# A change to a kernel

A Trainium2 kernel in raw Bass. Each change is traced through the code before it is run; then its result is given, and at the end why.

## The inputs

From the reference program:

~~~python
kernel_name = 'mk_perceiver_d1_seqx_r8_d2a0ea'
~~~

The reference program's inputs, by name, type and shape:

~~~text
x: float32 [128, 32, 128]
ctx_768: float32 [128, 257, 96]
L0_xattn_Wq: float32 [128, 1024]
L0_xattn_Wk: float32 [96, 1024]
L0_xattn_Wv: float32 [96, 1024]
L0_xattn_Wo: float32 [1024, 128]
L0_xattn_bo: float32 [128]
L0_attn_mix_k: float32 [1, 1, 128]
L0_attn_mix_v: float32 [1, 1, 128]
L0_attn_mix_r: float32 [1, 1, 128]
L0_attn_W_key: float32 [128, 128]
L0_attn_W_value: float32 [128, 128]
L0_attn_W_receptance: float32 [128, 128]
L0_attn_W_output: float32 [128, 128]
L0_attn_time_decay: float32 [16]
L0_attn_time_first: float32 [16]
L0_ffn_Wr: float32 [8, 128]
L0_ffn_br: float32 [8]
L0_ffn_W1: float32 [8, 512, 128]
L0_ffn_b1: float32 [8, 512]
L0_ffn_W2: float32 [8, 128, 512]
L0_ffn_b2: float32 [8, 128]
~~~

## The kernel

This version passes the check below. Parts that the changes do not touch are left out, as marked.

~~~python
from contextlib import ExitStack
import concourse.bass as bass
from concourse import mybir
ALU = mybir.AluOpType
ACT = mybir.ActivationFunctionType
AX = mybir.AxisListType
F32 = mybir.dt.float32
F16 = mybir.dt.float16
I32 = mybir.dt.int32
U32 = mybir.dt.uint32
P = 128
EPS = 1e-5
FMAX = 3.4028234663852886e38
def wait(eng, sem, value):
    if isinstance(value, int) and value <= 0:
        return
    eng.wait_ge(sem, value)
class Chain:
    def __init__(self, eng, sem):
        self.eng, self.sem, self.base, self.count = eng, sem, 0, 0
    def at(self, base):
        self.base, self.count = base, 0
    def link(self, ins):
        self.count += 1
        ins.then_inc(self.sem, 1)
        self.eng.wait_ge(self.sem, self.base + self.count)
    def mark(self, ins):
        self.count += 1
        ins.then_inc(self.sem, 1)
def perceiver_layer_kernel(nc, x, ctx, ctxT, WqT, WkT, WvT, Wo, bo, mixT, W4T, WrT, br, W1T, b1T_d, W2T, b2, out):
    B, N, C = x.shape
    _, M, CC = ctx.shape
    HD = WqT.shape[0]
    H = 16
    D = HD // H
    SCALE = float(D) ** -0.5
    TOK = B * N
    G = TOK // P
    GB = P // N
    QT = H * N // P
# ... lines 41 to 45 left out
    CH = 8
    CT = G // CH
    SEQ = CT * GB
    T = CT * P
    E = WrT.shape[1]
    FF = W1T.shape[2]
# ... lines 52 to 54 left out
    MG = 2
# ... lines 56 to 58 left out
    LR = R3 * QT
# ... lines 60 to 69 left out
    FR = 9
    NBLK = E * CAP + NT - CAP
    NBLK += -NBLK * TR % (2 * FR * P) // TR
# ... lines 73 to 79 stand in the diff
    def sem(name):
        return top.enter_context(nc.semaphore(name))
    with top:
        psum = top.enter_context(nc.psum_tensor("bank", [P, 8, 512], F32))
        bank = [psum[:, i, :] for i in range(8)]
        R = sb("R", [P, G, RW])
        X = R[:, :, 0:C]
        identf = sb("identf", [P, P])
# ... lines 88 to 91 left out
        std = sb("std", [P, G])
        rst = sb("rst", [P, G])
        tmpv = sb("tmpv", [P, G])
        varp = sb("varp", [P, G])
        xn = sb("xn", [P, 2, CT, C])
# ... lines 97 to 105 left out
        GQ = G // NQ
        consts = sb("consts", [P, 3, GQ])
# ... lines 108 to 147 left out
        s_var = sem("s_var")
        s_std = sem("s_std")
# ... lines 150 to 178 left out
        s_ql = sem("s_ql")
        s_S = sem("s_S")
        s_nmax = sem("s_nmax")
        s_exp = sem("s_exp")
# ... lines 183 to 190 left out
        s_Tl = sem("s_Tl")
        s_PV = sem("s_PV")
        s_Oh = sem("s_Oh")
        s_Ol = sem("s_Ol")
# ... lines 195 to 200 left out
        s_m = {n: sem("m_" + n) for n in ("w", "zero", "stat", "mv", "rs", "rs2", "xd", "xn", "xT", "xc", "k", "v", "r", "ek", "er", "er1", "sum",
# ... lines 202 to 204 left out
        s_w3r = [sem(f"s_w3r{h}") for h in range(4)]
        s_w3h = sem("s_w3h")
        s_w3l = sem("s_w3l")
        s_small = sem("s_small")
        s_rw = sem("s_rw")
        s_ftab = sem("s_ftab")
# ... lines 211 to 217 left out
        s_sorted = sem("s_sorted")
        s_route = sem("s_route")
        s_f = {n: sem("f_" + n) for n in ("xn", "xT", "xc", "lg", "rt")}
        s_xs = [sem(f"s_xs{u}") for u in range(4)]
        s_store = [sem(f"s_store{u}") for u in range(4)]
        s_t = {n: sem("t_" + n) for n in ("xn", "xT", "xh", "xl", "h", "hr", "hh", "hl", "y", "yb", "out")}
# ... lines 224 to 265 left out
        x3T = asb("x3T", [P, 2, T])
        wrT = asb("wrT", [P, E])
        brb = asb("brb", [P, E])
        lg = asb("lg", [P, G, E])
# ... lines 270 to 278 left out
        w1r = lsb("w1r", [P, E, FF])
        w2fr = lsb("w2fr", [P, E, FF])
        W1h = lsb("W1h", [P, E, FF], F16)
        W1l = lsb("W1l", [P, E, FF], F16)
        W2h = lsb("W2h", [P, E, FF], F16)
        W2l = lsb("W2l", [P, E, FF], F16)
# ... lines 285 to 333 left out
        def pe_scores(n, par, b, s4, tiles):
            wait(nc.tensor, s_cTh, n + 1)
            wait(nc.tensor, s_cT, n + 1)
            for t in tiles:
                wait(nc.tensor, s_exp, QT * n + 1 if t == 3 else QT * (n - 1) + (t or 3) + 1)
# ... lines 339 to 343 left out
        def pe_q(k, c, tok, b=3, free=None):
            wait(nc.tensor, s_ql, k if free is None else free)
# ... lines 346 to 351 left out
        def pe_pv_high(n, par, s8):
            wait(nc.tensor, s_Ol, n)
# ... lines 354 to 359 left out
        def pe_pv_low(n, par, s8, gp, b, pairs):
            wait(nc.tensor, s_Tl, n + 1)
# ... lines 362 to 364 left out
            if b == 0:
                wait(nc.tensor, s_z[gp], 16 * QT * pairs)
            for t in range(QT):
                last = nc.tensor.matmul(bank[6][0:CC, t * P:(t + 1) * P], Z[:, gp, b, t, :], L12[:, par, :],
                                        start=False, stop=(t == QT - 1))
            last.then_inc(s_PV, 1)
        def pe_y(n, part, par):
            wait(nc.tensor, s_res, n - 5)
            if n_static(n) == 5:
                wait(nc.tensor, s_abl, 8)
            for h in range(part * QT, part * QT + QT):
                for k, (o, w) in enumerate(((Oh, Bhi), (Oh, Blo), (Ol, Bhi))):
                    last = nc.tensor.matmul(bank[7][:, 512 - C:512], o[:, par, h, :], w[:, h, :],
                                            start=(h == part * QT and k == 0), stop=(h == part * QT + QT - 1 and k == 2))
            last.then_inc(s_y, 1)
        def pe_probsT(n, par, c):
            wait(nc.tensor, s_Tl, n)
            for t in range(QT):
                last = nc.tensor.transpose(bank[4 + c][:, t * P:(t + 1) * P], Pn[:, par, t, c * P:(c + 1) * P],
                                           identf[:, :])
            last.then_inc(s_T, 1)
        def n_static(n):
            return n if isinstance(n, int) else None
        def exists(n, last=B):
            return not isinstance(n, int) or 0 <= n < last
        def pe_step(it, j):
            n, g, jj, gp = where(it, j)
            if exists(n + 1):
                if (j + 1) % GB == 0:
                    wait(nc.tensor, s_ql, n + 5)
                pe_scores(n + 1, ((j + 1) // GB) % NP2, (j + 1) % GB, (j + 1) % 4, (0, 1, 2))
# ... lines 396 to 406 stand in the diff
                pe_scores(n + 1, ((j + 1) // GB) % NP2, (j + 1) % GB, (j + 1) % 4, (3,))
            if exists(n - 1):
                pe_pv_low(n - 1, (j - 1) % NP2, (j - 1) % NC8, ((j - 1) // GB) % NP2, (j - 1) % GB,
                          it + 1 + (j - 1) // NC8)
            if exists(n - 5):
# ... lines 412 to 421 stand in the diff
                wait(nc.tensor, s_elo, n + 1)
                wait(nc.tensor, s_L12, n)
                nc.tensor.transpose(bankh[7][:, 0:P], e12p[:, n_par(j), :], ident[:, :]).then_inc(s_left, 1)
            pe_mix(it, j, n)
# ... lines 426 to 431 stand in the diff
        UNIT = {4: 1, 6: 2, 8: 3, 10: 4, 12: 5, 14: 6, 21: 7}
        def pe_early(n):
            n = n_static(n)
            if n is not None and -1 <= n < 3:
                k = n + 1
                wait(nc.tensor, s_ql, n + 6)
                wait(nc.tensor, s_wvo, 32)
                for a in range(4):
                    lo, pair = (k % 2) * D, k // 2 * 4 + a
                    last = nc.tensor.matmul(bank[3][0:CC, a * C:(a + 1) * C], wvT[lo:lo + D, pair, :],
                                            wo_r[lo:lo + D, pair, :], start=True, stop=True)
                last.then_inc(s_ab, 1)
            if n in UNIT:
                wait(nc.tensor, s_ql, n + 6)
                wait(nc.tensor, s_xn1, UNIT[n] + 1)
                pe_norm_T(UNIT[n] % 2, 3, s_x1T)
        def act_early(n):
            n = n_static(n)
            if n is not None and -1 <= n < 3:
                k = n + 1
                wait(nc.scalar, s_ab, 5 + k)
                nc.scalar.activation(heads(Bhi, k), bank[3][0:CC, :].rearrange("p (a c) -> p a c", a=4), ACT.Copy)\
# ... lines 454 to 456 left out
            if n == 5:
                wait(nc.scalar, s_w2, 32)
                nc.scalar.activation(nlw[:, :], dcy, ACT.Exp).then_inc(s_texp, 1)
                wait(nc.scalar, s_m["zero"], 5)
# ... lines 461 to 464 left out
        def act_x1h(u):
            wait(nc.scalar, s_x1T, u + 1)
            nc.scalar.activation(x1h[:, T * u:T * (u + 1)], bank[3][:, :], ACT.Copy).then_inc(s_x1h, 1)
        def dve_x1l(u):
            wait(nc.vector, s_x1h, u + 1)
            nc.vector.tensor_tensor(x1l[:, T * u:T * (u + 1)], bank[3][:, :], x1h[:, T * u:T * (u + 1)],
                                    ALU.subtract).then_inc(s_x1l, 1)
# ... lines 472 to 487 left out
        def dve_early(n):
# ... lines 489 to 505 left out
            if n == 7:
                wait(nc.vector, s_texp, 2)
                nc.vector.reciprocal(iap[:, :], apw[:, :]).then_inc(s_tdve, 1)
# ... lines 509 to 514 left out
        def dve_early_end(n):
            n = n_static(n)
            if n is not None and -1 <= n < 3:
                k = n + 1
                wait(nc.vector, s_abh, 5 + k)
                nc.vector.tensor_tensor(heads(Blo, k), bank[3][0:CC, :].rearrange("p (a c) -> p a c", a=4),
                                        heads(Bhi, k), ALU.subtract).then_inc(s_abl, 1)
            if n in UNIT:
                dve_x1l(UNIT[n])
        def pool_rstd1(q):
# ... lines 525 to 529 left out
            nc.gpsimd.tensor_tensor(vep1, mv1[:, sl, 1], consts[:, 0, :], ALU.add).then_inc(s_ln1, 1)
            wait(nc.gpsimd, s_ln1, r + 1)
            nc.gpsimd.tensor_tensor(r0, vep1, consts[:, 1, :], ALU.pow).then_inc(s_ln1, 1)
            nc.gpsimd.tensor_tensor(hv, vep1, consts[:, 1, :], ALU.mult).then_inc(s_ln1, 1)
# ... lines 534 to 538 left out
            nc.gpsimd.tensor_tensor(cr, hv, consts[:, 2, :], ALU.add).then_inc(s_ln1, 1)
            wait(nc.gpsimd, s_ln1, r + 6)
            nc.gpsimd.tensor_tensor(rst1[:, sl], r0, cr, ALU.mult).then_inc(s_rst1, 1)
        def pool_bo(u):
            wait(nc.gpsimd, s_bob, 16)
            wait(nc.gpsimd, s_xn1, u + 1)
            xc = X[:, CT * u:CT * (u + 1), :]
            nc.gpsimd.tensor_tensor(xc, xc, bob[:, :].unsqueeze(1).broadcast_to([P, CT, C]), ALU.add).then_inc(s_bo, 1)
        def pool_early(n):
            n = n_static(n)
# ... lines 549 to 571 left out
        def pool_tables():
# ... lines 573 to 579 left out
                                    pattern=[[-HS, H], [0, HS]], channel_multiplier=1).then_inc(s_tab, 1)
            nc.gpsimd.wait_ge(s_tab, 4)
            nc.gpsimd.affine_select(out=bv, in_=bv, compare_op=ALU.is_ge, fill=0.0, base=HS - 1,
# ... lines 583 to 598 stand in the diff
                last = nc.tensor.matmul(bank[b][:, P + t * E:P + (t + 1) * E], x3T[:, i % 2, t * P:(t + 1) * P],
                                        wrT[:, :], start=True, stop=True)
            last.then_inc(s_f["rt"], 1)
        def act_unit_norm(i):
            wait(nc.scalar, s_f["xT"], i - 1)
            wait(nc.scalar, s_nmr, 1 + max(0, i - UA + 1))
            for t in range(CT):
                k = CT * i + t
# ... lines 607 to 617 stand in the diff
                                    bank[b][:, P:P + CT * E].rearrange("p (t e) -> p t e", e=E),
                                    brb[:, :].unsqueeze(1).broadcast_to([P, CT, E]), ALU.add)\
                .then_inc(s_f["lg"], 1)
        def pe_mix_free(it, j):
            prev = n_static(it)
            prev = None if prev is None else 8 * it + j - 1
            if prev is not None and -1 <= prev < 3:
                wait(nc.tensor, s_abl, 6 + prev)
            if prev in UNIT:
                wait(nc.tensor, s_x1l, UNIT[prev] + 1)
            if j == 0 and chunk(it, 4) is not None:
                wait(nc.tensor, s_m["res"], it - 3)
            if j == 1 and chunk(it, 2) is not None:
                wait(nc.tensor, s_m["xc"], it - 1)
            if j == 2 and chunk(it, 2) is not None:
                wait(nc.tensor, s_m["ek"], it - 1)
            if j == 3 and chunk(it, 2) is not None:
                wait(nc.tensor, s_m["esum"], it - 1)
            if j == 4 and chunk(it, 2) is not None:
                wait(nc.tensor, s_m["ekv"], it - 1)
            if j == 5 and chunk(it, 2) is not None:
                wait(nc.tensor, s_m["er"], it - 1)
            if j == 6 and chunk(it, 3) is not None:
                wait(nc.tensor, s_m["res"], it - 2)
        def pe_mix_bank(it, j, n):
            if exists(n + 5):
# ... lines 644 to 650 stand in the diff
                c = it - 2
                pe_mix_bank(it, j, n)
                wait(nc.tensor, s_m["xn"], c + 1)
                for t in range(MG):
                    last = nc.tensor.transpose(bank[3][:, t * P:(t + 1) * P], xn2[:, t, :], identf[:, :])
                last.then_inc(s_m["xT"], 1)
            if j == 1 and chunk(it, 2) is not None:
                c = it - 2
                pe_mix_bank(it, j, n)
                wait(nc.tensor, s_m["xc"], c + 1)
                if n_static(it) == 2:
# ... lines 662 to 692 left out
        def act_step(it, j):
            n, g, jj, gp = where(it, j)
            if exists(n - 1):
                wait(nc.scalar, s_PV, n - 2)
                for c in range(MC):
                    wait(nc.scalar, s_T, MC * (n - 1) + c + 1)
                    nc.scalar.activation(Th[:, n_par(j - 1), c, :], bank[4 + c][:, :], ACT.Copy).then_inc(s_Th, 1)
            for t in range(QT):
# ... lines 701 to 705 left out
                if exists(n + 1):
                    if t == 0:
                        wait(nc.scalar, s_elo, n)
                    wait(nc.scalar, s_nmax, (QT - 1) * (n + 1) + max(t, 1))
                    nc.scalar.activation(Pe[:, n_par(j + 1), t, :], bank[SB[t]][:, 0:M], ACT.Exp,
                                         bias=nmax[:, n_par(j + 1), t:t + 1],
# ... lines 712 to 719 stand in the diff
                wait(nc.scalar, s_PV, n)
                nc.scalar.activation(Oh[:, ((j - 1) // GB) % NP2, :, ((j - 1) % GB) * N:((j - 1) % GB + 1) * N],
# ... lines 722 to 731 stand in the diff
        def act_mix(it, j):
            if j == 0 and chunk(it, 2) is not None:
                c = it - 2
                wait(nc.scalar, s_m["k"], c)
                wait(nc.scalar, s_m["xm"], c)
                wait(nc.scalar, s_m["xT"], c + 1)
                nc.scalar.activation(xT33[:, :, 1:N + 1], time(bank[3][:, 0:MT]), ACT.Copy).then_inc(s_m["xc"], 1)
# ... lines 739 to 743 left out
            if j == 2 and chunk(it, 2) is not None:
# ... lines 745 to 748 left out
                nc.scalar.activation(esum[:, :], bank[3][:, 0:MT], ACT.Copy).then_inc(s_m["esum"], 1)
            if j == 4 and chunk(it, 2) is not None:
# ... lines 751 to 756 left out
                nc.scalar.activation(er1[:, :], er[:, :], ACT.Copy, bias=1.0).then_inc(s_m["er1"], 1)
        def q_view(buf, par, c):
            return buf[:, par, :, c * P:(c + 1) * P].rearrange("p b (h t) -> p h b t", h=QT)
        def act_q(k, par, c, b=3):
            wait(nc.scalar, s_q, k + 1)
            wait(nc.scalar, s_S, QT * (k - c) - QT * GB)
            nc.scalar.activation(q_view(qh, par, c), bank[b][0:CC, :].rearrange("p (h b t) -> p h b t", h=QT, b=GB),
                                 ACT.Copy).then_inc(s_qh, 1)
        def dve_q(k, par, c, b=3):
            wait(nc.vector, s_qh, k + 1)
            nc.vector.tensor_tensor(q_view(ql, par, c), bank[b][0:CC, :].rearrange("p (h b t) -> p h b t", h=QT, b=GB),
                                    q_view(qh, par, c), ALU.subtract).then_inc(s_ql, 1)
        def dve_step(it, j):
            n, g, jj, gp = where(it, j)
            if exists(n + 1):
                wait(nc.vector, s_S, QT * (n + 1) + 2)
                nc.vector.tensor_reduce(nmax[:, n_par(j + 1), 0:2], psum[:, 0:2, 0:M], AX.X, ALU.max, negate=True)\
                    .then_inc(s_nmax, 1)
            if exists(n - 1):
                wait(nc.vector, s_Th, MC * n)
                nc.vector.tensor_tensor(Tl[:, n_par(j - 1), :, :], psum[:, 4:4 + MC, :], Th[:, n_par(j - 1), :, :],
                                        ALU.subtract).then_inc(s_Tl, 1)
            for t in (2, 3):
# ... lines 780 to 783 left out
                if exists(n + 1):
                    wait(nc.vector, s_S, QT * (n + 1) + t + 1)
# ... lines 786 to 793 left out
            if exists(n + 1):
                wait(nc.vector, s_exp, QT * (n + 2))
                wait(nc.vector, s_pn, n)
                nc.vector.reciprocal(rsum[:, n_par(j + 1), :], sums[:, n_par(j + 1), :]).then_inc(s_rs, 1)
# ... lines 798 to 800 left out
            if exists(n):
                wait(nc.vector, s_left, n + 1)
                wait(nc.vector, s_PV, n - 1)
# ... lines 804 to 814 stand in the diff
                nc.vector.tensor_tensor(Ol[sl], bank[6][0:CC, :].rearrange("p (h t) -> p h t", h=H), Oh[sl],
# ... lines 816 to 824 stand in the diff
                wait(nc.vector, s_res, GB * (g - 1))
                wait(nc.vector, s_m["mv"], g - 3)
                wait(nc.vector, s_m["xd"], it - 1)
# ... lines 828 to 881 left out
        def dve_mix_c(it, j):
            if j == 1 and chunk(it, 3) is not None:
# ... lines 884 to 886 left out
                nc.vector.reciprocal(rec[:, :], denm[:, :]).then_inc(s_m["rec"], 1)
        def dve_mix_end(it, j):
            if j == 5 and chunk(it, 3) is not None:
                c = it - 3
                wait(nc.vector, s_m["y"], c + 1)
                xc = X[:, bass.ds(MG * c, MG), :]
                nc.vector.tensor_tensor(xc, xc, bank[3][:, 0:MT].rearrange("p (t c) -> p t c", t=MG), ALU.add)\
# ... lines 894 to 901 left out
        def pool_prep(n, s8, par, b):
            wait(nc.gpsimd, s_PV, n - 7)
            nc.gpsimd.tensor_tensor(chi[:, s8, :, :], raw[:, par, b, :, :],
                                    one[:, 0:1].unsqueeze(2).broadcast_to([P, MC, CC]), ALU.mult)\
                .then_inc(s_chi, 1)
            wait(nc.gpsimd, s_chi, n + 1)
            nc.gpsimd.tensor_tensor(clo[:, s8, :, :], raw[:, par, b, :, :], chi[:, s8, :, :], ALU.subtract)\
                .then_inc(s_clo, 1)
        def pool_cT(n, s4, par, b):
            wait(nc.gpsimd, s_cTh, n + 1)
            nc.gpsimd.tensor_tensor(cT[:, s4, 1, 0:M], rawT[:, par, b, :], cT[:, s4, 0, 0:M], ALU.subtract)\
                .then_inc(s_cT, 1)
        def pool_step(it, j):
            n, g, jj, gp = where(it, j)
            if exists(n + 1):
# ... lines 917 to 919 left out
                nc.gpsimd.tensor_tensor(Pn[:, par, :, :], Pe[:, par, :, :],
                                        rsum[:, par, :].unsqueeze(2).broadcast_to([P, QT, M]), ALU.mult)\
# ... lines 922 to 925 left out
                e12 = e12p[:, par, 0:LR].rearrange("p (r t) -> p r t", t=QT)
                nc.gpsimd.tensor_tensor(e12[:, 0:R3:2, :], lastcol.unsqueeze(1).broadcast_to([P, 2, QT]),
                                        one[:, 0:1].unsqueeze(2).broadcast_to([P, 2, QT]), ALU.mult).then_inc(s_ehi, 1)
                wait(nc.gpsimd, s_ehi, n + 2)
                nc.gpsimd.tensor_tensor(e12[:, 1, :], lastcol, e12[:, 0, :], ALU.subtract).then_inc(s_elo, 1)
            if exists(n + 4):
# ... lines 932 to 934 left out
                if (j + 4) % GB == 0:
                    wait(nc.gpsimd, s_ctxT[((j + 4) // GB) % NP2],
                         16 * (it + 1 + ((j + 4) // GB - ((j + 4) // GB) % NP2) // NP2))
# ... lines 938 to 943 stand in the diff
            mix_out(nc.gpsimd, it, j)
            mix_xm(nc.gpsimd, it, j)
            mix_states(nc.gpsimd, it, j)
        def pool_norm2(it, j):
            if j == 5 and chunk(it, 1) is not None:
# ... lines 949 to 952 left out
                nc.gpsimd.tensor_tensor(vep[:, :], mv[:, :, 1], consts[:, 0, 0:MG], ALU.add).then_inc(s_m["rs"], 1)
                wait(nc.gpsimd, s_m["rs"], r + 1)
                nc.gpsimd.tensor_tensor(rs0[:, :], vep[:, :], consts[:, 1, 0:MG], ALU.pow).then_inc(s_m["rs"], 1)
                nc.gpsimd.tensor_tensor(rsv[:, :], vep[:, :], consts[:, 1, 0:MG], ALU.mult).then_inc(s_m["rs"], 1)
# ... lines 957 to 961 left out
                nc.gpsimd.tensor_tensor(rsc[:, :], rsv[:, :], consts[:, 2, 0:MG], ALU.add).then_inc(s_m["rs"], 1)
                wait(nc.gpsimd, s_m["rs"], r + 6)
                wait(nc.gpsimd, s_m["xT"], c)
                nc.gpsimd.tensor_tensor(rst2[:, :], rs0[:, :], rsc[:, :], ALU.mult).then_inc(s_m["rs2"], 1)
            if j == 6 and chunk(it, 1) is not None:
                c = it - 1
                nc.gpsimd.tensor_tensor(xd[:, :, :], X[:, bass.ds(MG * c, MG), :],
                                        mv[:, :, 0:1].broadcast_to([P, MG, C]), ALU.subtract).then_inc(s_m["xd"], 1)
                wait(nc.gpsimd, s_m["rs2"], c + 1)
                wait(nc.gpsimd, s_m["xd"], c + 1)
                nc.gpsimd.tensor_tensor(xn2[:, :, :], xd[:, :, :], rst2[:, :].unsqueeze(2).broadcast_to([P, MG, C]),
                                        ALU.mult).then_inc(s_m["xn"], 1)
        def mix_dx(eng, it, j):
            if j == 0 and chunk(it, 2) is not None:
                c = it - 2
                wait(eng, s_m["xc"], c + 1)
                eng.tensor_tensor(time(dx[:, :]), xT33[:, :, 1:N + 1], xT33[:, :, 0:N], ALU.subtract)\
# ... lines 979 to 986 left out
        def mix_xm(eng, it, j):
            if j == 1 and chunk(it, 2) is not None:
# ... lines 989 to 992 left out
                eng.tensor_tensor(mdx[:, :, :], dx[:, :].unsqueeze(1).broadcast_to([P, 2, MT]),
                                        mix[:, 1:3].unsqueeze(2).broadcast_to([P, 2, MT]), ALU.mult).then_inc(s_m["mdx"], 1)
# ... lines 995 to 998 left out
        def mix_states(eng, it, j):
            if j == 2 and chunk(it, 2) is not None:
                c = it - 2
                wait(eng, s_m["cs"], 4 * c)
                wait(eng, s_m["esum"], c + 1)
                eng.tensor_tensor(time(fab[:, 1, :]), time(esum[:, :]), over_seqs(iap[:, 1:N + 1]), ALU.mult)\
                    .then_inc(s_m["fab"], 1)
            if j == 3 and chunk(it, 2) is not None:
                c = it - 2
                wait(eng, s_m["ekv"], c + 1)
                eng.tensor_tensor(time(fab[:, 0, :]), time(ekv[:, :]), over_seqs(iap[:, 1:N + 1]), ALU.mult)\
                    .then_inc(s_m["fab"], 1)
            if j in (4, 5) and chunk(it, 2) is not None:
                c, k = it - 2, 5 - j
                wait(eng, s_m["sst"], 2 * c)
                wait(eng, s_m["cs"], 4 * c + 2 * (j - 3))
                wait(eng, s_m["st"], 2 * c + j - 4)
                eng.tensor_tensor(time(sraw[:, k, :]), cs[:, k, :, 0:N], over_seqs(apw[:, 0:N]), ALU.mult)\
                    .then_inc(s_m["st"], 1)
        LIT = B // 8
        def pipeline(eng, step):
# ... lines 1020 to 1022 left out
            with eng.Fori(4, LIT - 1) as it:
                for j in range(-1, 7):
                    step(it, j)
            for j in range(-1, 7):
                step(LIT - 1, j)
            for j in range(-1, 5):
                step(LIT, j)
        def drain(step, it, a, b):
            for j in range(a, b):
                step(it, j)
        def time(a):
            return a.rearrange("p (s n) -> p s n", n=N)
        def over_seqs(a):
            return a.unsqueeze(1).broadcast_to([P, MS, N])
# ... lines 1037 to 1048 left out
        ln3 = Chain(nc.vector, s_lnc)
        def dve_var(a, b, part):
            wait(nc.vector, s_m["stat3"], b)
            wait(nc.vector, s_rst1, NQ)
            st = stats[:, a:b, :]
            ln3.mark(nc.vector.tensor_tensor(tmpv[:, a:b], st[:, :, 1], st[:, :, 4], ALU.add))
            ln3.mark(nc.vector.tensor_tensor(std[:, a:b], st[:, :, 1], st[:, :, 4], ALU.subtract))
            ln3.link(nc.vector.tensor_tensor(rst[:, a:b], st[:, :, 2], st[:, :, 5], ALU.add))
            ln3.mark(nc.vector.tensor_scalar(mean[:, a:b], tmpv[:, a:b], 0.5, None, ALU.mult))
            ln3.link(nc.vector.scalar_tensor_tensor(varp[:, a:b], std[:, a:b], 0.25, std[:, a:b], ALU.mult, ALU.mult))
# ... lines 1059 to 1070 stand in the diff
            ln3.link(nc.vector.tensor_tensor(rst[:, a:b], rst[:, a:b], tmpv[:, a:b], ALU.mult))
            nc.vector.scalar_tensor_tensor(nmr[:, a:b], mean[:, a:b], -1.0, rst[:, a:b], ALU.mult, ALU.mult)\
                .then_inc(s_nmr, 1)
            nc.vector.tensor_copy(R[:, a:b, C + 1], mean[:, a:b]).then_inc(s_row, 1)
            nc.vector.tensor_copy(R[:, a:b, C + 2], rst[:, a:b]).then_inc(s_row, 1)
        def dve_norm(i):
            wait(nc.vector, s_f["xT"], i - 1)
            for t in range(CT):
                k = CT * i + t
                last = nc.vector.tensor_scalar(xn[:, i % 2, t, :], X[:, k, :], mean[:, k:k + 1], rst[:, k:k + 1],
                                               ALU.subtract, ALU.mult)
            last.then_inc(s_f["xn"], 1)
        rank = Chain(nc.vector, s_route)
        def dve_hot(a, b):
            wait(nc.vector, s_ftab, 7)
            l, q, w, m = lg[:, a:b, :], eq[:, a:b, :], wt[:, a:b, :], mx[:, a:b]
            wide = [P, b - a, E]
            rank.link(nc.vector.tensor_reduce(m, l, AX.X, ALU.max))
            rank.link(nc.vector.tensor_tensor(q, l, m.unsqueeze(2).broadcast_to(wide), ALU.is_equal))
            rank.link(nc.vector.tensor_tensor(w, q, desc[:, :].unsqueeze(1).broadcast_to(wide), ALU.mult))
            rank.link(nc.vector.tensor_reduce(m, w, AX.X, ALU.max))
            nc.vector.tensor_tensor(hot[:, a:b, :], w, m.unsqueeze(2).broadcast_to(wide), ALU.is_equal).then_inc(s_hot, 1)
        def dve_rank(a, b, half):
            wait(nc.vector, s_hot, half + 1)
            wait(nc.vector, s_cnt, 2 * half + 2)
            rank.link(nc.vector.tensor_copy(cnt[:, a + 1:b + 1, :].rearrange("p g e -> p (g e)"),
# ... lines 1097 to 1104 left out
            wait(nc.vector, s_route, rank.count)
            q = eq[:, a:b, :]
            rank.link(nc.vector.tensor_tensor(q, bank[0][:, 0:(b - a) * E].rearrange("p (g e) -> p g e", e=E),
                                              run[:, a:b, :], ALU.add))
            rank.link(nc.vector.tensor_tensor(q, q, hot[:, a:b, :], ALU.mult))
            rank.link(nc.vector.tensor_reduce(posf[:, a:b], q, AX.X, ALU.add))
            nc.vector.tensor_copy(pos[:, a:b], posf[:, a:b]).then_inc(s_pos, 1)
            if half == 0:
                rank.link(nc.vector.tensor_copy(cnt[:, b, :], run[:, b, :]))
# ... lines 1114 to 1120 left out
        def pe_norm_T(par, b, s):
            for t in range(CT):
                last = nc.tensor.transpose(bank[b][:, t * P:(t + 1) * P], xn[:, par, t, :], identf[:, :])
            last.then_inc(s, 1)
        @block.sync
        def _(sp):
# ... lines 1127 to 1136 left out
            def load_z(g, par):
                wait(sp, s_PV, GB * (g - 1))
                for t in range(QT):
                    sp.dma_start(Z[t:LR:QT, par, :, t, :], zdram[:, bass.ds(GB * g, GB), :]).then_inc(s_z[par], 16)
# ... lines 1141 to 1146 left out
            sp.dma_start(bob[:, :], bo.rearrange("(o c) -> o c", o=1).broadcast_to([P, C])).then_inc(s_bob, 16)
# ... lines 1148 to 1150 left out
            for r, part in enumerate((c256h, c256h, c256l)):
                sp.dma_start(zdram[r], part[:, :]).then_inc(s_zd, 16)
# ... lines 1153 to 1162 left out
            sp.dma_start(brb[:, :], br.rearrange("(o e) -> o e", o=1).broadcast_to([P, E])).then_inc(s_rw, 16)
# ... lines 1164 to 1173 left out
            sp.dma_start(b2b[:, :, 0:C], b2.rearrange("(o e) d -> o e d", o=1).broadcast_to([P, E, C])).then_inc(s_w3, 16)
            for h in range(4):
                e2 = slice(E // 4 * h, E // 4 * (h + 1))
                sp.dma_start(w1r[:, e2, :], W1T[:, e2, :]).then_inc(s_w3r[h], 16)
                sp.dma_start(w2fr[:, e2, :], W2T[:, e2, :]).then_inc(s_w3r[h], 16)
            sp.wait_ge(s_te, 1)
            block_of = [sp.value_load(blki[0:1, s:s + 1], min_val=0, max_val=NBLK - 1) for s in range(NT)]
            sp.wait_ge(s_sorted, 16 * G)
# ... lines 1182 to 1191 left out
        def _(pool):
            nc.gpsimd.memset(identf[:, :], 0.0).then_inc(s_id, 1)
# ... lines 1194 to 1197 left out
            for i, value in enumerate((EPS, -0.5, 1.5)):
                nc.gpsimd.memset(consts[:, i, :], value).then_inc(s_m["zero"], 1)
            pool.wait_ge(s_const, 1)
            nc.gpsimd.tensor_copy(ident[:, :], identf[:, :]).then_inc(s_const, 1)
            nc.gpsimd.memset(e12p[:, :, :], 0.0).then_inc(s_raw0, 1)
            pool.wait_ge(s_m["zero"], 3)
# ... lines 1204 to 1208 left out
            nc.gpsimd.tensor_tensor(c256l[:, :], c256[:, :], c256h[:, :], ALU.subtract).then_inc(s_ch, 1)
# ... lines 1210 to 1218 left out
            drain(pool_norm2, LIT, 5, 7)
# ... lines 1220 to 1229 left out
            for half, (a, b) in enumerate(((0, GA), (GA, G))):
                pool.wait_ge(s_row, 3 if half == 0 else 7)
                pool.wait_ge(s_pos, half + 1)
                for g in range(a, b):
                    nc.gpsimd.indirect_dma_start(sorted_rows, bass.IndirectOffsetOnAxis(ap=pos[:, g:g + 1], axis=0),
                                                 R[:, g, :], None, bounds_check=NBLK * TR - 1).then_inc(s_sorted, 16)
            pool.wait_ge(s_te, 1)
            def pool_tile(it, u, expert):
# ... lines 1238 to 1240 left out
                if exists(s + 1, NT):
# ... lines 1242 to 1245 left out
                    nc.gpsimd.tensor_tensor(yb[:, w, :, :], xs[:, w, :, 0:C + 1],
                                            b2b[:, bass.ds(e, 1), :].broadcast_to([P, SUB, C + 1]), ALU.add)\
# ... lines 1248 to 1256 left out
        def _(act):
            for k in range(4):
                act.wait_ge(s_ab, k + 1)
                nc.scalar.activation(heads(Ahi, k), bank[4 + k][:, 0:4 * CC].rearrange("p (a c) -> p a c", a=4), ACT.Copy,
# ... lines 1261 to 1263 left out
            for b in range(GB - 1):
                act_cT(b, b, 0, b)
            for c in range(GB):
# ... lines 1267 to 1285 stand in the diff
                s = UN * it + u
                if exists(s, NT):
                    v = u % 2
# ... lines 1289 to 1296 left out
                if exists(s + 2, NT):
                    wait(act, s_t["h"], SUB * (s + 1))
                    wait(act, s_t["xT"], s + 3)
                    nc.scalar.activation(xsh[:, u % 2, :], bank[0][:, 0:TR], ACT.Copy).then_inc(s_t["xh"], 1)
                if exists(s, NT):
                    wait(act, s_t["y"], s - 3)
# ... lines 1303 to 1311 stand in the diff
            pe_warm(16)
            pe.wait_ge(s_w, 32)
            for k in range(4):
                for a in range(4):
                    lo, pair = (k % 2) * D, k // 2 * 4 + a
                    last = nc.tensor.matmul(bank[4 + k][:, a * CC:(a + 1) * CC], wqT[lo:lo + D, pair, :],
                                            wkT[lo:lo + D, pair, :], start=True, stop=True)
                last.then_inc(s_ab, 1)
            pe_warm(10)
            pe.wait_ge(s_xn1, 1)
            pe_norm_T(0, 3, s_x1T)
            pe_warm(6)
            pe.wait_ge(s_abl, 4)
            pe.wait_ge(s_x1l, 1)
            for c in range(GB):
# ... lines 1327 to 1346 stand in the diff
                if exists(s, NT):
                    e = expert(u)
                    wait(pe, s_t["xl"], s + 1)
                    wait(pe, s_t["hr"], s - 1)
                    pe.wait_ge(s_w3l, 2 * E)
                    for f in range(FC):
                        for k, (w, a) in enumerate(((W1h, xsh), (W1h, xsl), (W1l, xsh))):
# ... lines 1354 to 1358 left out
                if exists(s + 2, NT):
                    wait(pe, s_t["xn"], s + 3)
                    wait(pe, s_t["xl"], s + 2)
                    for m in range(SUB):
                        last = nc.tensor.transpose(bank[0][:, m * P:(m + 1) * P], xsn[:, v, m, :], identf[:, :])
                    last.then_inc(s_t["xT"], 1)
                if exists(s - 2, NT):
# ... lines 1366 to 1368 left out
                    pe.wait_ge(s_w3l, 2 * E)
                    for f in range(FC):
                        for k, (a, w) in enumerate(((hh, W2h), (hl, W2h), (hh, W2l))):
                            for m in range(SUB):
                                last = nc.tensor.matmul(bank[6 + m][:, 0:C], a[:, (u - 2) % UN, f, m * P:(m + 1) * P],
                                                        w[:, bass.ds(e, 1), f * P:(f + 1) * P].rearrange("p o c -> p (o c)"),
# ... lines 1375 to 1380 stand in the diff
            for k in range(4):
                dve.wait_ge(s_abh, k + 1)
                nc.vector.scalar_tensor_tensor(heads(Alo, k), bank[4 + k][:, 0:4 * CC].rearrange("p (a c) -> p a c", a=4),
                                               SCALE, heads(Ahi, k), ALU.mult, ALU.subtract).then_inc(s_abl, 1)
# ... lines 1385 to 1387 left out
            for c in range(GB):
                dve_q(c, 0, c, QB[c])
            pipeline(nc.vector, dve_step)
# ... lines 1391 to 1396 stand in the diff
            drain(dve_step, LIT + 1, -1, 1)
            mix_dx(nc.vector, LIT + 1, 0)
# ... lines 1399 to 1423 stand in the diff
            r = rank
            r.link(nc.vector.tensor_tensor(gt[:, :, :], run[:, G, :].unsqueeze(2).broadcast_to([P, E, CAP]), kk[:, :, :],
                                           ALU.is_gt))
            r.link(nc.vector.tensor_reduce(tiles[:, :], gt[:, :, :], AX.X, ALU.add))
            r.mark(nc.vector.tensor_scalar(spare[:, :], tiles[:, :], -1.0, float(CAP), ALU.mult, ALU.add))
            r.link(nc.vector.tensor_tensor_scan(ends[:, :], onesr[:, 0:E], tiles[:, :], 0.0, ALU.mult, ALU.add))
            r.link(nc.vector.tensor_tensor(ge[:, :, :], ti[:, :, :], ends[:, :].unsqueeze(1).broadcast_to([P, NL, E]),
                                           ALU.is_ge))
            r.link(nc.vector.tensor_tensor(gew[:, :, :], ge[:, :, :], spare[:, :].unsqueeze(1).broadcast_to([P, NL, E]),
                                           ALU.mult))
            r.link(nc.vector.tensor_reduce(blkf[:, :], gew[:, :, :], AX.X, ALU.add))
            r.link(nc.vector.tensor_tensor(blki[:, :], blkf[:, :], si[:, :], ALU.add))
            r.link(nc.vector.tensor_reduce(te[:, :], ge[:, :, :], AX.X, ALU.add))
            r.link(nc.vector.tensor_scalar(tep[:, :], te[:, :], float(E - 1), None, ALU.min))
            digit = lambda k: tep[:, k:NL:PK]
            r.link(nc.vector.tensor_copy(pkf[:, :], digit(PK - 1)))
# ... lines 1440 to 1451 stand in the diff
                if exists(s + 2, NT):
                    v = u % 2
                    wait(dve, s_t["h"], SUB * (s + 1))
                    wait(dve, s_t["xh"], s + 3)
                    nc.vector.tensor_tensor(xsl[:, v, :], bank[0][:, 0:TR], xsh[:, v, :], ALU.subtract)\
# ... lines 1457 to 1465 left out
                if exists(s + 3, NT):
                    v, w = (u + 1) % 2, (u + 3) % UN
                    wait(dve, s_xs[w], 16 * (it + 1 + (u + 3) // UN))
                    wait(dve, s_t["xT"], s + 2)
                    for m in range(SUB):
                        last = nc.vector.tensor_scalar(xsn[:, v, m, :], xs[:, w, m, 0:C], xs[:, w, m, C + 1:C + 2],
                                                       xs[:, w, m, C + 2:C + 3], ALU.subtract, ALU.mult)
                    last.then_inc(s_t["xn"], 1)
                if exists(s, NT):
                    wait(dve, s_t["y"], s - 3)
                    wait(dve, s_t["hh"], s + 1)
                    nc.vector.tensor_tensor(hl[:, u % UN, :, :], hr[:, u % 2, :, :], hh[:, u % UN, :, :], ALU.subtract)\
# ... lines 1478 to 1480 left out
def kernel(**inputs):
# ... lines 1482 to 1487 left out
    B, M, CC = ctx.shape
    C = given['x'].shape[2]
    main = ctx[:, :M - 1].reshape(B, (M - 1) // 2, 2, CC).transpose(0, 3, 2, 1).reshape(B, CC, M - 1)
    w1, w2 = given['L0_ffn_W1'], given['L0_ffn_W2']
    E, FF, _ = w1.shape
# ... lines 1493 to 1498 left out
        _np.stack(per_channel, axis=1),
# ... lines 1500 to 1516 left out
~~~

## The check

Each version is built for the chip and then run in the instruction-level simulator with its race detector on. The run must end, and the outputs must be finite and agree with the reference within bounds. A version can fail by a data race, a semaphore race, a deadlock, NaN or inf, wrong values, a read of memory that it has not written, or a refusal by the build. The simulator fills memory that was never written with NaN and refuses most reads of bytes that still belong to an earlier tile. The race detector takes semaphore waits and drains, with what follows from them, as order. Queue order serves between TensorE's matmuls and transposes, except in the row-tile case below; on another engine it does not order a compute instruction's write after an earlier compute instruction's read, whatever the distance. It also counts as data races, when nothing orders them, two engines on one PSUM bank and 32-partition quadrant, reads included; two matmuls from different row tiles of one tiling mode into one bank and quadrant; and two Pool instructions in which different Q7 cores both read or both write the same 16 partitions, the cores being counted from each operand's start partition. A wait on an engine's compute instruction covers its earlier compute instructions. Most reads of SBUF or PSUM bytes last written under another tensor's name are refused, padding included.

## Change 1, to the kernel above

~~~diff
--- before.py
+++ after.py
@@ -73,7 +73,6 @@
     NF = NBLK * TR // (FR * P)
     GA = G * 3 // 4
     UA = GA // CT
-    U0 = 8 * (B // 8) - 3
     top = ExitStack()
     def sb(name, shape, dt=F32):
         return top.enter_context(nc.sbuf_tensor(name, shape, dt))
@@ -396,11 +395,6 @@
             if exists(n + 5):
                 pe_mix_free(it, j)
                 pe_q(n + 5, (j + 1) % GB, bass.ds(P * (g + 1 + (jj + 1) // GB), P))
-            elif unit_at(n) is not None:
-                wait(nc.tensor, s_ql, B)
-                wait(nc.tensor, s_f["xc"], unit_at(n))
-                pe_mix_free(it, j)
-                pe_unit_T(unit_at(n), 3)
             if exists(n - 1):
                 pe_pv_high(n - 1, (j - 1) % NP2, (j - 1) % NC8)
             if exists(n + 1):
@@ -412,10 +406,7 @@
                 if jj == 1:
                     wait(nc.tensor, s_Ol, GB * g)
                 wait(nc.tensor, s_L12, n if n_static(n) is None else min(n, B))
-                wait(nc.tensor, s_f["lg"], units_before(n - 1))
                 pe_y(n, (jj + 3) % GB, gp if jj == 0 else 1 - gp)
-            if unit_at(n - 1) is not None:
-                pe_unit_logits(unit_at(n - 1), 7)
             if exists(n):
                 wait(nc.tensor, s_pn, n + 1)
                 pe_probsT(n, n_par(j), 0)
@@ -426,6 +417,11 @@
             pe_early(n)
             if exists(n):
                 pe_probsT(n, n_par(j), 1)
+            if n_static(n) == B + 3:
+                pe_unit_T(0)
+            if n_static(n) == B + 4:
+                pe_unit_T(1)
+                pe_unit_logits(0)
         def chunk(it, back):
             c = it - back
             return c if exists(c, MCH) else None
@@ -583,16 +579,19 @@
                                     pattern=[[HS, H], [0, HS]], channel_multiplier=-1).then_inc(s_tab, 1)
             nc.gpsimd.memset(xT33[:, :, 0:1], 0.0).then_inc(s_m["zero"], 1)
             nc.gpsimd.memset(cs[:, :, :, 0:1], 0.0).then_inc(s_m["zero"], 1)
-        def unit_at(n):
-            n = n_static(n)
-            return n - U0 if n is not None and U0 <= n < U0 + UA else None
-        def units_before(n):
-            n = n_static(n)
-            return 0 if n is None else min(max(n - U0, 0), UA)
-        def pe_unit_T(i, b):
+        LB = (0, 1, 2, 6)
+        def x3_bank(i):
+            return 4 + i % 2
+        def pe_unit_T(i):
+            wait(nc.tensor, s_Tl, B)
+            wait(nc.tensor, s_f["xc"], i - 1)
             wait(nc.tensor, s_f["xn"], i + 1)
-            pe_norm_T(i % 2, b, s_f["xT"])
-        def pe_unit_logits(i, b):
+            pe_norm_T(i % 2, x3_bank(i), s_f["xT"])
+        def pe_unit_logits(i):
+            b = LB[i % 4]
+            wait(nc.tensor, s_exp, QT * B)
+            wait(nc.tensor, s_Ol, B)
+            wait(nc.tensor, s_f["lg"], i - 3)
             wait(nc.tensor, s_f["xc"], i + 1)
             wait(nc.tensor, s_rw, 32)
             for t in range(CT):
@@ -607,11 +606,12 @@
                 last = nc.scalar.activation(xn[:, i % 2, t, :], X[:, k, :], ACT.Identity, bias=nmr[:, k:k + 1],
                                             scale=rst[:, k:k + 1])
             last.then_inc(s_f["xn"], 1)
-        def act_unit_x3T(i, b):
+        def act_unit_x3T(i):
             wait(nc.scalar, s_f["rt"], i - 1)
             wait(nc.scalar, s_f["xT"], i + 1)
-            nc.scalar.activation(x3T[:, i % 2, :], bank[b][:, :], ACT.Copy).then_inc(s_f["xc"], 1)
-        def dve_unit_logits(i, b):
+            nc.scalar.activation(x3T[:, i % 2, :], bank[x3_bank(i)][:, :], ACT.Copy).then_inc(s_f["xc"], 1)
+        def dve_unit_logits(i):
+            b = LB[i % 4]
             wait(nc.vector, s_rw, 32)
             wait(nc.vector, s_f["rt"], i + 1)
             nc.vector.tensor_tensor(lg[:, CT * i:CT * (i + 1), :],
@@ -644,7 +644,6 @@
                 wait(nc.tensor, s_ql, n + 6)
             else:
                 wait(nc.tensor, s_ql, B)
-                wait(nc.tensor, s_f["xc"], units_before(n + 1))
                 pe_mix_free(it, j)
         def pe_mix(it, j, n):
             if j == 0 and chunk(it, 2) is not None:
@@ -712,8 +711,6 @@
                                          accum_out=sums[:, n_par(j + 1), t:t + 1]).then_inc(s_exp, 1)
                 if t == 0 and exists(n + 5):
                     act_q(n + 5, (gp + 1 + (jj + 1) // GB) % NP2, (j + 1) % GB)
-                if t == 0 and unit_at(n) is not None:
-                    act_unit_x3T(unit_at(n), 3)
             if exists(n - 1):
                 if (j - 1) % GB == 0:
                     wait(nc.scalar, s_y, GB * (g - 1))
@@ -722,10 +719,11 @@
                                      bank[6][0:CC, :].rearrange("p (h t) -> p h t", h=H), ACT.Copy).then_inc(s_Oh, 1)
             act_mix(it, j)
             act_early(n)
-            if n_static(n) == U0 - 3:
-                act_std(0, GA, 0)
-            if unit_at(n + 1) is not None:
-                act_unit_norm(unit_at(n + 1))
+            if n_static(n) in (B + 2, B + 3, B + 4):
+                i = n_static(n) - B - 2
+                act_unit_norm(i)
+                if i:
+                    act_unit_x3T(i - 1)
         def act_cT(n, s4, par, b):
             wait(nc.scalar, s_S, QT * (n - 3))
             nc.scalar.activation(cT[:, s4, 0, 0:M], rawT[:, par, b, :], ACT.Copy).then_inc(s_cTh, 1)
@@ -804,11 +802,8 @@
                 nc.vector.tensor_copy(L12[:, n_par(j), :], bankh[7][:, 0:P]).then_inc(s_L12, 1)
             if exists(n - 5):
                 wait(nc.vector, s_y, n - 4)
-                wait(nc.vector, s_f["rt"], units_before(n))
                 tile = X[:, bass.ds(g - (2 if jj == 0 else 1), 1), :].rearrange("p o c -> p (o c)")
                 nc.vector.tensor_tensor(tile, tile, bank[7][:, 512 - C:512], ALU.add).then_inc(s_res, 1)
-            if unit_at(n - 1) is not None:
-                dve_unit_logits(unit_at(n - 1), 7)
             if exists(n - 1):
                 wait(nc.vector, s_Oh, n)
                 sl = (slice(None), ((j - 1) // GB) % NP2, slice(None), slice(((j - 1) % GB) * N, ((j - 1) % GB + 1) * N))
@@ -816,9 +811,9 @@
                                         ALU.subtract).then_inc(s_Ol, 1)
             dve_mix_end(it, j)
             dve_early_end(n)
-            if n_static(n) == U0 - 4:
+            if n_static(n) == B - 3:
                 dve_var(0, GA, 0)
-            if n_static(n) == U0 - 2:
+            if n_static(n) == B + 1:
                 dve_rstd(0, GA, 0)
         def dve_stat_waits(it, j, n, g, jj):
             if jj == 1 and exists(g - 2, G):
@@ -938,6 +933,8 @@
                 pool_cT(n + 4, (j + 4) % 4, ((j + 4) // GB) % NP2, (j + 4) % GB)
             pool_mix(it, j)
             pool_early(n)
+            if n_static(n) == B - 1:
+                pool_rst(0, GA, 0)
         def pool_mix(it, j):
             pool_norm2(it, j)
             mix_dx(nc.gpsimd, it, j)
@@ -1059,12 +1056,18 @@
             ln3.link(nc.vector.tensor_scalar(tmpv[:, a:b], rst[:, a:b], 1.0 / C, EPS, ALU.mult, ALU.add))
             nc.vector.tensor_tensor(varp[:, a:b], varp[:, a:b], tmpv[:, a:b], ALU.add).then_inc(s_var, 1)
             wait(nc.vector, s_var, part + 1)
+        def pool_rst(a, b, part):
+            wait(nc.gpsimd, s_var, part + 1)
+            wait(nc.gpsimd, s_m["zero"], 3)
+            nc.gpsimd.tensor_tensor(rst[:, a:b], varp[:, a:b], consts[:, 1, 0:1].broadcast_to([P, b - a]), ALU.pow)\
+                .then_inc(s_std, 1)
         def act_std(a, b, part):
             wait(nc.scalar, s_var, part + 1)
             nc.scalar.activation(std[:, a:b], varp[:, a:b], ACT.Sqrt).then_inc(s_std, 1)
         def dve_rstd(a, b, part):
             wait(nc.vector, s_std, part + 1)
-            ln3.link(nc.vector.reciprocal(rst[:, a:b], std[:, a:b]))
+            if part:
+                ln3.link(nc.vector.reciprocal(rst[:, a:b], std[:, a:b]))
             ln3.link(nc.vector.tensor_tensor(tmpv[:, a:b], rst[:, a:b], rst[:, a:b], ALU.mult))
             ln3.link(nc.vector.tensor_tensor(tmpv[:, a:b], tmpv[:, a:b], varp[:, a:b], ALU.mult))
             ln3.link(nc.vector.tensor_scalar(tmpv[:, a:b], tmpv[:, a:b], -0.5, 1.5, ALU.mult, ALU.add))
@@ -1267,19 +1270,25 @@
                 act_q(c, 0, c, QB[c])
             pipeline(nc.scalar, act_step)
             drain(act_step, LIT, 5, 7)
-            drain(act_step, LIT + 1, -1, 3)
+            for i in range(3, UA):
+                act_unit_norm(i)
+                act_unit_x3T(i - 1)
+            act_unit_x3T(UA - 1)
+            drain(act_step, LIT + 1, -1, 5)
             act_std(GA, GA + CT, 1)
             act_unit_norm(UA)
-            drain(act_step, LIT + 1, 3, 5)
-            act_unit_x3T(UA, 4)
-            for k in range(2 * E):
-                dst, src = ((W1h, w1r), (W2h, w2fr))[k % 2]
-                act.wait_ge(s_w3r[k // 4], 32)
-                nc.scalar.activation(dst[:, k // 2, :], src[:, k // 2, :], ACT.Copy).then_inc(s_w3h, 1)
+            def act_w(ks):
+                for k in ks:
+                    dst, src = ((W1h, w1r), (W2h, w2fr))[k % 2]
+                    act.wait_ge(s_w3r[k // 4], 32)
+                    nc.scalar.activation(dst[:, k // 2, :], src[:, k // 2, :], ACT.Copy).then_inc(s_w3h, 1)
+            act_w(range(0, 8))
             drain(act_step, LIT + 1, 5, 7)
+            act_unit_x3T(UA)
+            act_w(range(8, 2 * E))
             drain(act_step, LIT + 2, -1, 7)
             act_std(GA + CT, G, 2)
-            act_unit_x3T(UA + 1, 5)
+            act_unit_x3T(UA + 1)
             act.wait_ge(s_te, 1)
             act.wait_ge(s_f["lg"], CH)
             def act_tile(it, u, expert):
@@ -1303,9 +1312,9 @@
                     wait(act, s_t["hr"], s + 1)
                     nc.scalar.activation(hh[:, u % UN, :, :], hr[:, u % 2, :, :], ACT.Copy).then_inc(s_t["hh"], 1)
             over_tiles(act, act_tile)
-        def pe_warm(count):
+        def pe_warm(count, b=2):
             for _ in range(count):
-                nc.tensor.matmul(bank[2][:, 0:P], identf[:, :], identf[:, :], start=True, stop=True)
+                nc.tensor.matmul(bank[b][:, 0:P], identf[:, :], identf[:, :], start=True, stop=True)
         @block.tensor
         def _(pe):
             pe.wait_ge(s_const, 2)
@@ -1327,20 +1336,28 @@
                 pe_q(c, c, slice(0, P), QB[c], 0)
             pipeline(nc.tensor, pe_step)
             pe.wait_ge(s_res, GB * G)
-            drain(pe_step, LIT, 5, 7)
+            drain(pe_step, LIT, 5, 6)
+            for i in range(2, UA):
+                pe_unit_T(i)
+                pe_unit_logits(i - 1)
+            pe_unit_logits(UA - 1)
             pe_rank(0, GA, 0)
-            drain(pe_step, LIT + 1, -1, 4)
-            pe_unit_T(UA, 4)
-            drain(pe_step, LIT + 1, 4, 5)
-            pe_unit_logits(UA, 6)
-            drain(pe_step, LIT + 1, 5, 7)
-            drain(pe_step, LIT + 2, -1, 7)
-            pe_unit_T(UA + 1, 5)
-            pe_unit_logits(UA + 1, 2)
+            drain(pe_step, LIT, 6, 7)
+            drain(pe_step, LIT + 1, -1, 6)
+            pe_unit_T(UA)
+            pe_unit_logits(UA)
+            drain(pe_step, LIT + 1, 6, 7)
+            drain(pe_step, LIT + 2, -1, 5)
+            pe_warm(8, 7)
+            drain(pe_step, LIT + 2, 5, 6)
+            pe_warm(6, 7)
+            pe_unit_T(UA + 1)
+            pe_unit_logits(UA + 1)
             pe_rank(GA, G, 1)
             pe.wait_ge(s_f["lg"], CH)
             pe.wait_ge(s_te, 1)
-            pe_warm(32)
+            pe.wait_ge(s_sorted, 16 * G)
+            pe_warm(14)
             def pe_tile(it, u, expert):
                 s = UN * it + u
                 v = u % 2
@@ -1375,6 +1392,13 @@
                                                         start=(f == 0 and k == 0), stop=(f == FC - 1 and k == 2))
                     last.then_inc(s_t["y"], 1)
             over_tiles(pe, pe_tile)
+        def dve_w(ks):
+            for k in ks:
+                hi, lo = ((W1h, W1l), (W2h, W2l))[k % 2]
+                wait(nc.vector, s_w3h, k + 1)
+                src = (w1r, w2fr)[k % 2]
+                nc.vector.tensor_tensor(lo[:, k // 2, :], src[:, k // 2, :], hi[:, k // 2, :], ALU.subtract)\
+                    .then_inc(s_w3l, 1)
         @block.vector
         def _(dve):
             dve_moments1(range(GQ))
@@ -1391,6 +1415,9 @@
             drain(dve_step, LIT, 5, 6)
             mix_states(nc.vector, LIT, 5)
             drain(dve_step, LIT, 6, 7)
+            for i in range(UA):
+                dve_unit_logits(i)
+            dve.wait_ge(s_f["lg"], UA)
             dve_hot(0, GA)
             dve.wait_ge(s_ftab, 12)
             dve_rank(0, GA, 0)
@@ -1399,25 +1426,27 @@
             mix_xm(nc.vector, LIT + 1, 1)
             drain(dve_step, LIT + 1, 1, 2)
             mix_out(nc.vector, LIT + 1, 1)
-            dve_var(GA, GA + CT, 1)
-            dve_rstd(GA, GA + CT, 1)
             for j in range(2, 4):
                 dve_step(LIT + 1, j)
                 mix_states(nc.vector, LIT + 1, j)
-            for j in range(4, 6):
-                dve_step(LIT + 1, j)
-                mix_states(nc.vector, LIT + 1, j)
-            dve_unit_logits(UA, 6)
+            dve_var(GA, GA + CT, 1)
+            drain(dve_step, LIT + 1, 4, 5)
+            mix_states(nc.vector, LIT + 1, 4)
+            dve_rstd(GA, GA + CT, 1)
+            drain(dve_step, LIT + 1, 5, 6)
+            mix_states(nc.vector, LIT + 1, 5)
+            dve_w(range(0, 4))
             drain(dve_step, LIT + 1, 6, 7)
             drain(dve_step, LIT + 2, -1, 2)
             mix_out(nc.vector, LIT + 2, 1)
+            dve_unit_logits(UA)
             drain(dve_step, LIT + 2, 2, 7)
             dve_var(GA + CT, G, 2)
             dve_rstd(GA + CT, G, 2)
             wait(dve, s_nmr, 3)
             wait(dve, s_lnc, ln3.count)
             dve_norm(UA + 1)
-            dve_unit_logits(UA + 1, 2)
+            dve_unit_logits(UA + 1)
             dve.wait_ge(s_f["lg"], CH)
             dve_hot(GA, G)
             dve_rank(GA, G, 1)
@@ -1440,12 +1469,7 @@
             for k in range(PK - 2, -1, -1):
                 r.link(nc.vector.scalar_tensor_tensor(pkf[:, :], pkf[:, :], float(E), digit(k), ALU.mult, ALU.add))
             nc.vector.tensor_copy(pk[:, :], pkf[:, :]).then_inc(s_te, 1)
-            for k in range(2 * E):
-                hi, lo = ((W1h, W1l), (W2h, W2l))[k % 2]
-                dve.wait_ge(s_w3h, k + 1)
-                src = (w1r, w2fr)[k % 2]
-                nc.vector.tensor_tensor(lo[:, k // 2, :], src[:, k // 2, :], hi[:, k // 2, :], ALU.subtract)\
-                    .then_inc(s_w3l, 1)
+            dve_w(range(4, 2 * E))
             dve.wait_ge(s_te, 1)
             def dve_tile(it, u, expert):
                 s = UN * it + u
~~~

### Trace

1. The hunks, in order.
- `U0` is removed.
- `pe_step`: the in-pipeline `pe_unit_T(.,3)`, the `s_f["lg"]` wait before `pe_y` and `pe_unit_logits(.,7)` go. `pe_unit_T(0)` is added at n = B+3, `pe_unit_T(1)` and `pe_unit_logits(0)` at B+4.
- Unit helpers: transposes go to bank 4 + i%2, logits to `LB[i % 4]` = 0, 1, 2, 6. New waits are on `s_Tl`, `s_exp`, `s_Ol`, `xc`, `lg`.
- `pe_mix_bank` loses its `xc` wait.
- `act_step`: `act_std(0, GA, 0)` goes; norms run at B+2..B+4, x3T copies at B+3 and B+4.
- `dve_step`: the `rt` wait and the bank 7 logits go; `dve_var` runs at B-3, `dve_rstd` at B+1.
- `pool_rst(0, GA, 0)` at B-1 writes `rst` and raises `s_std`; `dve_rstd` skips the reciprocal for part 0.
- The ACT, PE and DVE tails are reordered; `pe_warm(.,7)` writes bank 7; `act_w` and `dve_w` are split; PE waits on `s_sorted`.

2. Numbers. `CH = 8` and `UA = GA // CT` = (3G/4)/(G/8) = 6, so units run 0..7. `pe_mix_free` uses `8 * it + j - 1` as the previous step, so n = 8·it + j. `LIT = B // 8`, and `pipeline` ends with j = -1..4 of LIT, that is n = B-1..B+4 for B a multiple of 8. Steps B-3 (LIT-1, j = 5) to B+4 lie outside the `Fori` and are static, so every new `n_static` test fires once.

3. `pool_rst`: is the operand set legal and ordered? It is `tensor_tensor` with `ALU.pow` on SBUF operands, the form `pool_rstd1` uses, with `consts[:, 1, 0:1]` = -0.5 broadcast along the free axis. All operands start at partition 0, so each Q7 core keeps its 16 partitions. `wait(nc.gpsimd, s_m["zero"], 3)` covers the memsets of `consts`. The write of `rst` follows DVE's read `tensor_scalar(tmpv, rst, ...)`, an earlier instruction than the one that raises `s_var`, so `s_var >= 1` covers it. `dve_rstd` reads `rst` after `s_std >= 1`. Its first write, to `tmpv`, follows the read in `dve_var` through `wait(nc.vector, s_var, part + 1)`. The Newton step y·(1.5 − 0.5·v·y²) takes y = v^-0.5, the same quantity as 1/sqrt(v).

4. `s_std` now has two producers: can a wait be met by either? Pool gives 1. `act_std(.,1)` waits `s_var >= 2`, raised by `dve_var(GA, GA+CT, 1)`, which DVE issues after `dve_rstd(0, GA, 0)` has waited `s_std >= 1`. ACT's increment is thus ordered after Pool's, and the values 1, 2, 3 each have one source.

5. Banks 4 and 5. `pe_unit_T(i)` waits `s_Tl >= B`, the last DVE read of `psum[:, 4:4+MC]`, itself behind `s_Th`. Unit 0 writes bank 4, unit 1 bank 5; unit 2 waits `xc >= 1`, ACT's read of bank 4 for unit 0; unit 7 waits `xc >= 6`, the read of bank 5 for unit 5. `xn[:, i%2]` is rewritten after `xT >= i-1`, and `x3T[:, i%2]` after `rt >= i-1`. These buffers are closed.

6. Logit banks: unit 0→0, 1→1, 2→2, 3→6, 4→0, 5→1, 6→2, 7→6. `s_exp >= QT*B` covers the ACT reads of the score banks, whose DVE reductions precede them via `s_nmax`. `s_Ol >= B` covers bank 6. `lg >= i-3` gives unit 4 `lg >= 1` (bank 0 read), unit 5 `lg >= 2`, unit 7 `lg >= 4` (bank 6 read for unit 3). Reuse among units is ordered.

7. Does the wait of PE on `lg` form a cycle? PE runs step B+5, then T2, L1, T3, L2, T4, L3, T5, L4, L5. L4 needs `dve_unit_logits(0)`, which DVE issues only after `dve_step(LIT, 6)`, while PE has moved its own step (LIT, 6) after `pe_rank`. The printed DVE work at j = 5 waits `s_m["y"]` of chunk it-3, from a PE step before the loop by the `j == 6` wait on `res` in `pe_mix_free`. The DVE work at j = 6 is left out. The printed j = 6 work is the Pool/DVE norm of chunk it-1, which waits `xT >= c` from j = 0. No cycle follows from printed lines. ACT steps B+5 and B+6 print no mix work except `er1` near j = 4, which waits on no PE step 6 in the printed part.

8. ACT against PE in the loop. ACT: norm2, x3T1 at B+4; then norm3 (needs `xT >= 2`), x3T2 (`rt >= 1`, `xT >= 3`), norm4, x3T3, norm5, x3T4, x3T5 (`rt >= 4`, `xT >= 6`). PE T3 needs norm3 and `xc >= 2`; L2 needs `xc >= 3`. Each wait is met by an earlier item of the other queue. At B+2 ACT waits `s_nmr >= 1` from DVE at B+1, which waits Pool at B-1, which waits DVE at B-3. That chain runs forward.

9. `pe_rank(0, GA, 0)` against the logits in banks 0 and 1. `dve_rank` reads bank 0, which unit 4 used. DVE now has `dve.wait_ge(s_f["lg"], UA)` before `dve_hot(0, GA)`, so `s_hot` follows all six bank reads and the writes of `lg`. The body of `pe_rank` is left out.

10. The later tail. ACT: `act_std(.,1)` after step (LIT+1, 4) needs `dve_var` after DVE j = 3; `dve_rstd(.,1)` follows DVE j = 4; `act_unit_norm(6)` waits `s_nmr >= 2` from it. DVE j = 4 `mix_states` waits `cs`, `sst`, `st`; `er1` of ACT j = 4 precedes `act_std`. PE T6 comes after j = 5 and needs norm6; L6 needs x3T6, which follows `act_w(0..7)` and ACT j = 5, 6. Those steps precede any need of PE j = 6 in the printed lines. `dve_unit_logits(6)` follows `mix_out(LIT+2, 1)`, and only L7 (`lg >= 4`) and the `lg >= CH` waits come after it.

11. `pe_warm(8, 7)` writes bank 7 columns 0:128. The last DVE reads of bank 7 are the `L12` copy and the residual add; `pe.wait_ge(s_res, GB * G)` covers both, GB·G being B. The removed `xc` wait guarded bank 3 and the removed `rt` and `lg` waits guarded bank 7, which units no longer use. `drain(pe_step, LIT + 2, 5, 6)` omits j = 6 of LIT+2.

12. Weights. `s_w3h` counts 0..7, then 8..2E-1, in order; `dve_w(range(0, 4))` waits `k + 1`, met by the first `act_w`. `s_w3l` still totals 2E. Whether `W1h` and its kin (`lsb`) share bytes with buffers still live is left out; `w1r` loads from the same allocator keep their place, and the copies wait on `s_w3r`. `s_sorted >= 16*G` needs Pool, which needs `s_pos` from `dve_rank(GA, G, 1)`, behind `pe_rank`, already issued.

13. Weighing. No printed line yields a race, a cycle or an illegal operand. The riskiest new access is the logits matmul into bank 0 for unit 4, closed by `wait(nc.tensor, s_f["lg"], i - 3)`, followed by bank 7 in `pe_warm`, closed by `s_res`. The remaining risk lies in unseen j = 6 work and `pe_rank`. The forecast is a pass.

Verdict before the run: it passes the check (chance of passing: 66 in 100).

### Result

The version passed the check. It also gave the right result on a Trainium2 chip.

## Why change 1 passed

A near version failed with a data race:

~~~text
RaceCondition: Single-core race (core 0)
READ(lg) without proper synchronization with prior op WRITE(lg) which is DVE instruction #1762, but this READ is only synchronized with DVE instructions through #1761.
Prior Instruction I-12988 : DVE TensorTensor wait:S[f_rt]>=3 out=[dt.float32@lg_set+64:[[256, 128], [1, 32]]] in=[dt.float32@bank_set+1152:[[4096, 128], [1, 32]], dt.float32@brb_set:[[8, 128], [0, 4], [1, 8]]] op=AluOpType.add  update:S[f_lg]++1
Current Instruction I-12999 : DVE TensorReduce wait:S[s_ftab]>=7 out=[dt.float32@mx_set:[[32, 128], [1, 24]]] in=[dt.float32@lg_set:[[256, 128], [8, 24], [1, 8]]] op=AluOpType.max axis=AxisListType.X  update:S[s_route]++1
~~~

From that version to this one:

~~~diff
--- before.py
+++ after.py
@@ -1418,4 +1418,5 @@
             for i in range(UA):
                 dve_unit_logits(i)
+            dve.wait_ge(s_f["lg"], UA)
             dve_hot(0, GA)
             dve.wait_ge(s_ftab, 12)
~~~

The change moves the logits of units 0 to 5 out of `dve_step` into a DVE loop that runs straight into `dve_hot(0, GA)`. Each `dve_unit_logits(i)` writes 4 groups of `lg` and raises `s_f["lg"]`; the first `tensor_reduce` of `dve_hot` reads all 24 groups and itself waits only `s_ftab >= 7`. The line `dve.wait_ge(s_f["lg"], UA)` orders that read after all six writes.

The near version lacks exactly that line. Its message names I-12988, the write for unit 2 (`f_rt>=3`, `lg_set+64`, 2·4·8 elements in), and I-12999, the reduce over `[8, 24]`. The read was ordered only through DVE instruction #1761; the write is #1762. The earlier writes were likely covered through PE: `dve_unit_logits(5)` waits `rt >= 6`, and `pe_unit_logits(5)` waits `lg >= i - 3` = 2, which covers units 0 and 1 only.

The rule comes from the message and the check: a DVE read needs a wait that covers the DVE write, directly or through another engine, or an explicit drain; queue order is not enough. The Trainium skill, "VectorE: DVE Perf Modes", states that a read directly after a write on that engine can see stale data without a semaphore, and that one intervening instruction removed it. For unit 2, three writes intervene, so the two differ there; unit 5's write is directly adjacent, where they agree (not run on a chip without the line).

The trace in hindsight. Step 9 decided it: `dve.wait_ge(s_f["lg"], UA)` orders `dve_hot` after the six writes of `lg`. One detail of step 7 is false: the printed `j == 6` block of `pool_norm2` runs on Pool alone and waits on `rs2` and `xd`; the `xT` wait stands before that block. The step's conclusion holds. Steps 7, 9, 10 and 12 rested on left-out lines: the j = 6 blocks, `pe_rank` and the `lsb` layout. The run settles these doubts: no cycle, no race and no refused read arose from them. Step 13 ranked bank 0 reuse and `pe_warm` on bank 7 as riskiest; the near run shows the fault that appeared in practice was the same-engine read of `lg`, closed in step 9.

To carry over. When DVE writes that raise a semaphore are moved to stand directly before a DVE read of the same buffer, check that the reader waits for the full count, here `s_f["lg"] >= UA`. Waits inherited through another engine may cover only the first writes.
